# A change to a kernel

A Trainium2 kernel in raw Bass. Each change is traced through the code before it is run; then its result is given, and at the end why.

## The inputs

The reference program's inputs, by name, type and shape:

~~~text
x: float32 [32, 256, 256]
adj: float32 [32, 256, 256]
nodemask: float32 [32, 256]
L0_gnn_W: float32 [256, 512]
L1_gnn_W1: float32 [512, 256]
L1_gnn_b1: float32 [512]
L1_gnn_gamma: float32 [512]
L1_gnn_beta: float32 [512]
L1_gnn_W2: float32 [256, 512]
L1_gnn_b2: float32 [256]
L2_gnn_Wqk: float32 [256, 512]
L2_gnn_Wv: float32 [256, 256]
L3_gnn_Wv: float32 [256, 256]
L3_gnn_bv: float32 [256]
L3_gnn_aw: float32 [512, 1]
L3_gnn_ab: float32 [1]
L3_gnn_Wk: float32 [3, 256, 256]
L3_gnn_bk: float32 [3, 256]
~~~

## The kernel

This version passes the check below. Parts that the changes do not touch are left out, as marked.

~~~python
import math
import concourse.bass as bass
from concourse import mybir
from contextlib import ExitStack
F32 = mybir.dt.float32
F32R = mybir.dt.float32r
ALU = mybir.AluOpType
ACT = mybir.ActivationFunctionType
AX = mybir.AxisListType
P = 128
B, N, F = 32, 256, 256
KN = N // P
KF = F // P
H1 = 512
KH = H1 // P
NO = N + 2
RING = 4
FILL = 4
ENDS_FIRST, ENDS_LAST = 0, 2
EPS_DEG, EPS_LN, EPS_SUM = 1e-6, 1e-5, 1e-12
TINY = 1.2e-38
SLOPE = 0.2
class Batch:
    def __init__(self, number):
        self.c = number
        self.is_first = number == 0
    def follows(self, n):
        return self.c >= n
    def at_ends(self):
        return self.c < ENDS_FIRST or self.c >= B - ENDS_LAST
    def number(self):
        return self.c
    def count(self, n, k):
        return self.c * n + k
    def done(self):
        return self.c + 1
    def before(self, d=0):
        return self.c - d
    def slot(self, ring):
        return self.c % ring
    def dma_done(self, ring):
        return 16 * (self.c // ring + 1)
class Step:
    def __init__(self, sem, k, n):
        self.sem, self.k, self.n = sem, k, n
    def done(self, b):
        return b.count(self.n, self.k + 1)
class Norm:
    def __init__(self, name, sb, sem, chain, t, s_t, var=None):
        def col(what):
            return sb(f"{name}_{what}", [P, KN])
# ... lines 52 to 60 left out
def steps_of(eng, stages, fill, drain):
    for stage, *norm, n in fill:
        stage(*norm, *batch(n))
    for t in range(FILL, B):
        for stage, *norm, skew in stages:
            if 0 <= t - skew < B:
                stage(*norm, Batch(t - skew))
    for stage, *norm, n in drain:
        stage(*norm, Batch(B + n))
def batch(n):
    return () if n is None else (Batch(n),)
def resnorm_kernel(nc, at_d, xt_d, xm_d, w_l0_d, w1_d, w2_d, wqk_d, wv2_d, w3_d, wv3_d,
                   aw_d, cols_d, b2_d, bk_d, ab_d, ident_d, out_d):
    ctx = ExitStack()
    with ctx:
        def sb(name, shape, dt=F32):
            return ctx.enter_context(nc.sbuf_tensor(name, shape, dt))
        def sem(name):
            return ctx.enter_context(nc.semaphore(name))
        def sems(names):
            return [sem(n) for n in names.split()]
# ... lines 82 to 141 left out
        z3 = y01[:, :, F:2 * F]
        al = sb("al", [P, KN, N])
        alh, all_ = sb("alh", [P, KN, N], F32R), sb("all", [P, KN, N], F32R)
        rsum, rrec = sb("rsum", [P, KN]), sb("rrec", [P, KN])
        z3h, z3l = sb("z3h", [P, KN, F], F32R), sb("z3l", [P, KN, F], F32R)
        xo = sb("xo", [P, 2, KN, F])
        def over(tile, k):
            return tile.rearrange("p a b -> p (a b)").rearrange("p (k f) -> p k f", k=k)
        def slots(tile):
            return tile[:, 0:2, :, :].rearrange("p a b c -> p a (b c)")
# ... lines 152 to 156 left out
        bank = [ctx.enter_context(nc.psum_tensor(f"bank{i}", [P, 512], F32)) for i in range(8)]
        A0, B0, A1, B1, A2, B2, A3, B3 = bank
        DN_ROWS = A0[:, N:2 * N]
        SLOPE_EXPS = B3[:, N:2 * N], B3[:, 0:N]
        def tiles(ps, n=KN, w=F):
            return ps[:, 0:n * w].rearrange("p (m f) -> p m f", f=w)
        def f(ap):
            return ap.bitcast(F32)
        def chain(name, n):
            s = sem(name)
            return [Step(s, k, n) for k in range(n)]
# ... lines 168 to 181 left out
        stored = [sem(f"stored{i}") for i in range(2)]
# ... lines 183 to 214 left out
        s_y01mm, s_y01, s_y0b, s_p2mm, s_z3 = sems(
            "y01_done y01_ready y0b_ready p2_done z3_ready")
        s_z3h, s_z3l, s_p1mm, s_r3, s_t3 = sems(
            "z3h_ready z3l_ready p1_done r3_ready t3_ready")
        s_xo = sem("out_ready")
        s_r1h2 = sem("r1h_half_ready")
        s_mu, s_mq, s_var = chain("hidden_var_step", 3)
        HIDDEN = 4
# ... lines 223 to 231 left out
        def mask_of(b, m):
            return xm[:, b.slot(RING), KN * F + m:KN * F + m + 1]
        def ready(eng, s, b):
            if isinstance(s, Step):
                eng.wait_ge(s.sem, s.done(b))
            else:
                eng.wait_ge(s, b.done())
        def reuse(eng, s, b):
            if b.follows(1):
                eng.wait_ge(s, b.before())
# ... lines 242 to 244 left out
        def _(sp):
            def load_at(b):
                sp.dma_start(at[:, b.slot(RING), :, :], at_d[b.number(), :, :, :]).then_inc(at_in[b.slot(RING)], 16)
            def load_xt(b):
                sp.dma_start(xt[:, b.slot(2), :, :], xt_d[b.number(), :, :, :]).then_inc(xt_in[b.slot(2)], 16)
            def load_xm(b):
                sp.dma_start(xm[:, b.slot(RING), :], xm_d[b.number(), :, :]).then_inc(xm_in[b.slot(RING)], 16)
            parameters = (
                ((w0_raw, w_l0_d),),
                ((cols[:, :], cols_d), (w2_raw[:, :, :], w2_d), (w1_raw, w1_d), (b2_half[:, :], b2_d)),
                ((wqk_raw, wqk_d), (l2_raw[:, :, F:2 * F], wv2_d)),
                ((aw_raw[:, :, :], aw_d), (wv3_raw, wv3_d), (w3_raw[:, :, 0:3 * F], w3_d), (bk_raw, bk_d),
                 (ab_b[:, :], ab_d)))
            def load_parameters(n):
                for dst, src in parameters[n]:
                    sp.dma_start(dst, src).then_inc(w_in[n], 16)
            def load_ident():
                sp.dma_start(ident[:, :], ident_d).then_inc(ident_in, 16)
            def load_w0():
                load_parameters(0)
            def load_w1_w2():
                load_parameters(1)
            def load_l2():
                load_parameters(2)
            def load_l3():
                load_parameters(3)
            def load_x(b):
                if b.follows(2):
                    sp.wait_ge(s_x0tl, b.before(1))
                load_xt(b)
                if b.follows(RING):
                    sp.wait_ge(s_w2, b.before(RING - 1))
                    sp.wait_ge(s_x2ml, b.before(RING - 1))
                load_xm(b)
            def load_adj(b):
                if b.follows(RING):
                    sp.wait_ge(s_al, b.before(RING - 1))
                load_at(b)
            def store(b):
                sp.wait_ge(s_xo, b.count(KN, KN))
                sp.dma_start(out_d[b.number(), :, :, :], xo[:, b.slot(2), :, :]).then_inc(stored[b.slot(2)], 16)
            stages = [(load_x, 0), (load_adj, 1), (store, 6)]
            fill = [
                (load_w0, None), (load_adj, 0), (load_x, 0), (load_adj, 1), (load_ident, None), (load_w1_w2, None),
                (load_adj, 2), (load_l3, None), (load_l2, None), (load_x, 1), (load_x, 2), (load_x, 3),
            ]
            drain = [
                (store, -6), (load_adj, -1), (store, -5), (store, -4), (store, -3), (store, -2), (store, -1),
            ]
            steps_of(sp, stages, fill, drain)
            for s in stored:
                sp.wait_ge(s, 16 * B // 2)
        @block.tensor
        def _(pe):
            def mm(out, lhs, rhs, start, stop):
                return nc.tensor.matmul(out, lhs, rhs, start=start, stop=stop)
            def product(out, lhs, rhs, k_tiles, rhs_last=False, low_ready=None):
                last_terms = [(1, 0), (0, 1)] if rhs_last else [(0, 1), (1, 0)]
                for n, (l, r) in enumerate([(0, 0)] + last_terms):
                    if n == 2 and low_ready:
                        low_ready()
                    for k in range(k_tiles):
                        last = mm(out, lhs(k)[l], rhs(k)[r], n == 0 and k == 0, n == 2 and k == k_tiles - 1)
                return last
            def at_first(m, wait):
                return wait if m == 0 else None
            def cut(m):
                return slice(m * P, (m + 1) * P)
            def spread(out, column):
                return nc.tensor.transpose(out, column.to_broadcast([P, P]), ident[:, :])
            def transposes(ps, src, s_src, b):
                for m in range(KN):
                    pe.wait_ge(s_src, b.count(KN, m + 1))
                    for k in range(KF):
                        last = nc.tensor.transpose(tiles(ps)[:, k, cut(m)], src[:, m, cut(k)], ident[:, :])
                return last
            def sums_g():
                pe.wait_ge(c_gamma, 1)
                pe.wait_ge(s_memset, 1)
                for k in range(KH):
                    last = mm(A1[:, 0:F], ones[:, :], g_raw[:, k, :], k == 0, k == KH - 1)
                last.then_inc(c_mean, 1)
            def beta_w2():
                pe.wait_ge(c_beta, 1)
                pe.wait_ge(w_in[1], 16 * n_parameters[1])
                for k in range(KH):
                    last = mm(B1[:, 0:F], beta_b[:, k, :], w2_raw[:, k, :], k == 0, k == KH - 1)
                last.then_inc(c_c2mm, 1)
            def qk():
                pe.wait_ge(w_in[2], 16 * n_parameters[2])
                for m in range(KF):
                    for k in range(KF):
                        last = mm(tiles(A2)[:, m, :], wqk_raw[:, k, cut(m)], wqk_raw[:, KF + k, :], k == 0, k == KF - 1)
                last.then_inc(c_m, 1)
            def wva():
                pe.wait_ge(w_in[3], 16 * n_parameters[3])
                for m in range(KF):
                    for k in range(KF):
                        last = mm(A3[:, 2 * m:2 * m + 2], wv3_raw[:, k, cut(m)], aw_raw[:, k, :], k == 0, k == KF - 1)
                last.then_inc(c_u, 1)
            def bva():
                pe.wait_ge(c_bv, 1)
                pe.wait_ge(w_in[3], 16 * n_parameters[3])
                for k in range(KF):
                    last = mm(B3[:, 0:2], bv_b[:, k, :], aw_raw[:, k, :], k == 0, k == KF - 1)
                last.then_inc(c_e, 1)
            def first(b, s, n=1):
                if b.is_first:
                    pe.wait_ge(s, n)
# ... lines 354 to 373 left out
            def l0_dn_rows(b):
                first(b, ident_in, 16)
                ready(pe, s_dnv, b)
                ready(pe, s_sl, b)
                for m in range(KN):
                    last = spread(DN_ROWS[:, cut(m)], dnv[:, b.slot(RING), m:m + 1])
                last.then_inc(s_dntr, 1)
# ... lines 381 to 427 left out
            def l1_y(b):
                h = b.slot(2)
                ready(pe, s_uh, b)
                for m in range(KN):
                    last = product(tiles(A1)[:, m, :], lambda k: (ssh[:, h, k, cut(m)], ssl[:, h, k, cut(m)]),
                                   lambda k: (uh[:, k, :], ul[:, k, :]), KN, True,
                                   at_first(m, lambda: ready(pe, s_ul, b)))
                last.then_inc(s_ymm, 1)
            def l2_tr(b):
                first(b, c_m2)
                reuse(pe, s_esum, b)
                transposes(A2, x2[:, b.slot(2), :, :], s_x2, b).then_inc(s_x2tr, 1)
# ... lines 440 to 448 left out
            def l2_v(b):
                ready(pe, s_q, b)
                for m in range(KN):
                    last = product(tiles(B2)[:, m, :], lambda k: (x2th[:, k, cut(m)], x2tl[:, k, cut(m)]),
                                   lambda k: (w2h[:, k, F:2 * F], w2l[:, k, F:2 * F]), KF)
                last.then_inc(s_v2mm, 1)
            def l2_agg(b):
                s = b.slot(RING)
                ready(pe, s_x2mh, b)
                ready(pe, s_x2tl, b)
                for m in range(KN):
                    last = product(tiles(A2)[:, m, :], lambda k: (ath[:, s, k, cut(m)], atl[:, s, k, cut(m)]),
                                   lambda k: (x2mh[:, k, :], x2ml[:, k, :]), KN, True,
                                   at_first(m, lambda: ready(pe, s_x2ml, b)))
                last.then_inc(s_aggmm, 1)
            def l2_w_rows(b):
                ready(pe, s_w2, b)
                for m in range(KN):
                    last = spread(A2[:, cut(m)], wdot[:, m:m + 1])
                last.then_inc(s_wtr, 1)
            def l3_tr(b):
                transposes(B2, x3[:, b.slot(2), :, :], s_x3, b).then_inc(s_x3tr, 1)
            def l3_y2(b):
# ... lines 472 to 474 left out
                for m, ps in enumerate((B3, A3)):
                    last = product(ps[:, 0:NO], lambda k: (x3th[:, k, cut(m)], x3tl[:, k, cut(m)]),
                                   lambda k: (w3h[:, k, 2 * F:3 * F + 2], w3l[:, k, 2 * F:3 * F + 2]), KF,
                                   low_ready=at_first(m, lambda: ready(pe, s_x3tl, b)))
                    last.then_inc(s_y2mm, 1)
            def l3_si_rows(b):
                ready(pe, s_sji, b)
                pe.wait_ge(s_y2l, b.count(KN, 1))
                for m in range(KN):
                    last = spread(B3[:, cut(m)], sji[:, m, 1:2])
                last.then_inc(s_sitr, 1)
            def l3_y01(b):
                pe.wait_ge(s_y2l, b.count(KN, KN))
                ready(pe, s_sji, b)
                for m, ps in enumerate((A3, B3)):
                    if m == 1:
                        ready(pe, s_el, b)
                    last = product(ps[:, :], lambda k: (x3th[:, k, cut(m)], x3tl[:, k, cut(m)]),
                                   lambda k: (w3h[:, k, 0:2 * F], w3l[:, k, 0:2 * F]), KF)
                    last.then_inc(s_y01mm, 1)
            def l3_p2(b):
                ready(pe, s_alh, b)
                pe.wait_ge(s_y2l, b.count(KN, KN))
                for m, ps in enumerate((A3, B3)):
                    pe.wait_ge(s_y01, b.count(KN, m + 1))
                    last = product(ps[:, 0:NO], lambda k: (alh[:, k, cut(m)], all_[:, k, cut(m)]),
                                   lambda k: (y2h[:, k, :], y2l[:, k, :]), KN,
                                   low_ready=at_first(m, lambda: ready(pe, s_all, b)))
                last.then_inc(s_p2mm, 1)
            def l3_p1(b):
                ready(pe, s_z3h, b)
                for m in range(KN):
                    last = product(tiles(A3)[:, m, :], lambda k: (alh[:, k, cut(m)], all_[:, k, cut(m)]),
                                   lambda k: (z3h[:, k, :], z3l[:, k, :]), KN, True,
                                   at_first(m, lambda: ready(pe, s_z3l, b)))
                last.then_inc(s_p1mm, 1)
            stages = [
                (l2_w_rows, 3), (l1_v, 2), (l0_dn_rows, 1), (l3_y01, 4), (l0_y, 0), (l3_p2, 4), (l1_sx, 1),
                (l1_y, 2), (l0_az, 0), (l3_tr, 3), (l3_p1, 4), (l1_r, 1), (l2_tr, 2), (l3_y2, 3), (l1_s, 0),
                (l2_q, 2), (l2_agg, 2), (l3_si_rows, 3), (l2_v, 2),
            ]
            fill = [
                (l0_y, 0), (l0_az, 0), (sums_g, None), (beta_w2, None), (l1_s, 0), (qk, None), (l0_dn_rows, 0),
                (wva, None), (l0_y, 1), (l1_sx, 0), (l0_az, 1), (l1_r, 0), (bva, None), (l1_s, 1), (l1_v, 0),
                (l0_dn_rows, 1), (l0_y, 2), (l1_y, 0), (l1_sx, 1), (l0_az, 2), (l1_r, 1), (l2_tr, 0), (l1_s, 2),
                (l2_q, 0), (l2_agg, 0), (l2_v, 0), (l2_w_rows, 0), (l1_v, 1), (l0_dn_rows, 2), (l0_y, 3),
                (l1_sx, 2), (l1_y, 1), (l0_az, 3), (l3_tr, 0), (l1_r, 2), (l2_tr, 1), (l3_y2, 0), (l1_s, 3),
                (l2_q, 1), (l2_agg, 1), (l3_si_rows, 0), (l2_v, 1),
# ... lines 523 to 533 left out
        def _(act):
            def copy(out, src, **kw):
                return nc.scalar.activation(out, src, ACT.Identity, **kw)
            def normalise(n, out, s_out, b):
                ready(act, norms[n].s_shift, b)
                for m in range(KN):
                    copy(out[:, m, :], norms[n].t[:, m, :], bias=norms[n].shift[:, m:m + 1],
                         scale=norms[n].rs[:, m:m + 1]).then_inc(s_out, 1)
            def high_w0():
                act.wait_ge(w_in[0], 16 * n_parameters[0])
                copy(w0h[:, :, :], w0_raw).then_inc(c_w0h, 1)
            def high_w1():
                act.wait_ge(w_in[1], 16 * n_parameters[1])
                copy(w1h[:, :, :], w1_raw).then_inc(c_w1h, 1)
            def high_g():
                act.wait_ge(c_gc, 1)
                copy(gh[:, :, 0:F], g_raw[:, :, :]).then_inc(c_gh, 1)
            def high_w2():
                act.wait_ge(c_m2, 1)
                act.wait_ge(w_in[2], 16 * n_parameters[2])
                copy(w2h[:, :, :], l2_raw[:, :, :]).then_inc(c_w2h, 1)
            def high_w3():
                act.wait_ge(c_u3, 1)
                act.wait_ge(w_in[3], 16 * n_parameters[3])
                copy(w3h[:, :, :], w3_raw[:, :, :]).then_inc(c_w3h, 1)
            def l0_split_x(b):
                act.wait_ge(xt_in[b.slot(2)], b.dma_done(2))
                if b.follows(1):
                    act.wait_ge(s_y0mm, b.count(KN, 0))
                copy(x0th[:, :, :], xt[:, b.slot(2), :, :]).then_inc(s_x0th, 1)
            def l0_split_at(b):
                s = b.slot(RING)
                act.wait_ge(at_in[s], b.dma_done(RING))
                copy(ath[:, s, :, :], at[:, s, :, :]).then_inc(s_ath, 1)
            def l0_z(b):
                for m, ps in enumerate((A0, B0)):
# ... lines 570 to 574 left out
                    copy(zh[:, m, 0:F], ps[:, F:2 * F])
                    copy(t0[:, m, :], ps[:, 0:F]).then_inc(s_zh, 1)
            def l0_x1(b):
                reuse(act, s_x1b, b)
                reuse(act, s_x1l, b)
                normalise(0, x1, s_x1, b)
            def l0_x1h(b):
                act.wait_ge(s_x1, b.count(KN, KN))
                reuse(act, s_sxmm, b)
                copy(x1h[:, :, :], x1[:, :, :]).then_inc(s_x1h, 1)
            def l1_sh(b):
                ready(act, s_smm, b)
                if b.follows(2):
                    act.wait_ge(s_ymm, b.before(1))
                for m, ps in enumerate((A0, B0)):
                    copy(ssh[:, b.slot(2), m, :], ps[:, 0:N]).then_inc(s_sh, 1)
            def l1_uh(b):
                ready(act, s_u, b)
                reuse(act, s_ymm, b)
                copy(uh[:, :, :], u[:, :, :]).then_inc(s_uh, 1)
            def l0_hbh(b):
                h = b.slot(2)
                ready(act, s_ht, b)
                ready(act, s_beh, b)
                reuse(act, s_smm, b)
                for k in range(KN):
                    last = copy(hbh[:, k, 0:N], f(ht[:, h, k, :]), scale=f(beh[:, k:k + 1]))
                last.then_inc(s_hbh, 1)
            def l0_dn_rows(b):
                ready(act, s_dntr, b)
                reuse(act, s_sxd, b)
                copy(dnr[:, :], DN_ROWS).then_inc(s_dnr, 1)
            def l0_hbl(b):
                h = b.slot(2)
                ready(act, s_ht, b)
                ready(act, s_bel, b)
                reuse(act, s_smm, b)
                for k in range(KN):
                    last = copy(hbl[:, k, 0:N], f(ht[:, h, k, :]), scale=bel[:, k:k + 1])
                last.then_inc(s_hbl, 1)
            def l1_sxh(b):
                ready(act, s_sxd, b)
                if b.follows(1):
                    act.wait_ge(s_rmm, b.count(2, 0))
                copy(sxh[:, :, :], tiles(B1)).then_inc(s_sxh, 1)
            def l1_r1(b):
                for m in range(KH):
                    if m % 2 == 0:
                        act.wait_ge(s_rmm, b.count(2, m // 2 + 1))
                    ps = tiles((A1, B1)[m // 2])[:, m % 2, :]
                    last = nc.scalar.activation(ps, ps, ACT.Relu, bias=b1c[:, m:m + 1])
                    if m % 2:
                        last.then_inc(s_r1, 1)
# ... lines 628 to 635 left out
            def l1_r1h(b):
                reuse(act, s_vmm, b)
                for m in range(2):
                    act.wait_ge(s_r1, b.count(2, m + 1))
                    copy(r1h[:, 2 * m:2 * m + 2, :], tiles((A1, B1)[m])).then_inc(s_r1h2, 1)
            def l1_x2(b):
                normalise(1, x2[:, b.slot(2), :, :], s_x2, b)
            def l1_x2mh(b):
                act.wait_ge(s_x2, b.count(KN, KN))
                reuse(act, s_aggmm, b)
                for m in range(KN):
                    last = copy(x2mh[:, m, :], x2[:, b.slot(2), m, :], scale=mask_of(b, m))
                last.then_inc(s_x2mh, 1)
            def l2_x2th(b):
                ready(act, s_x2tr, b)
                reuse(act, s_v2mm, b)
                copy(x2th[:, :, :], tiles(A2)).then_inc(s_x2th, 1)
            def l2_q(b):
                ready(act, s_qmm, b)
                reuse(act, s_w2, b)
                copy(qv[:, :, 0:F], tiles(B2)).then_inc(s_q, 1)
            def l2_exp(b):
                ready(act, s_nmx, b)
                nc.scalar.activation(ew[:, :], wdot[:, :], ACT.Exp, bias=nmx[:, 0:1], scale=-1.0)
                nc.scalar.activation(ejunk[:, :], A2[:, 0:N], ACT.Exp, bias=nmx[:, 0:1], scale=-1.0,
                                     accum_out=esum[:, 0:1]).then_inc(s_esum, 1)
            def l2_x3(b):
                normalise(2, x3[:, b.slot(2), :, :], s_x3, b)
            def l3_x3th(b):
                ready(act, s_x3tr, b)
                if b.follows(1):
                    act.wait_ge(s_y01mm, b.count(KN, 0))
                copy(x3th[:, :, :], tiles(B2)).then_inc(s_x3th, 1)
            def l3_y2h(b):
                reuse(act, s_p2mm, b)
                for m, ps in enumerate((B3, A3)):
                    act.wait_ge(s_y2mm, b.count(KN, m + 1))
                    copy(y2h[:, m, 0:F], ps[:, 0:F]).then_inc(s_y2h, 1)
            def l3_exps(b):
                ready(act, s_sitr, b)
                reuse(act, s_all, b)
                for m in range(KN):
                    nc.scalar.activation(al[:, m, :], B3[:, 0:N], ACT.Exp, bias=sji[:, m, 0:1])
                for m, half in enumerate(SLOPE_EXPS):
                    last = nc.scalar.activation(half, B3[:, 0:N], ACT.Exp, bias=sjs[:, m:m + 1], scale=SLOPE)
                last.then_inc(s_ee, 1)
            def l3_alh(b):
                ready(act, s_al, b)
                reuse(act, s_p1mm, b)
                copy(alh[:, :, :], al[:, :, :]).then_inc(s_alh, 1)
            def l3_y01(b):
                reuse(act, s_z3l, b)
                if b.follows(1):
                    act.wait_ge(s_xo, b.count(KN, 0))
                for m, ps in enumerate((A3, B3)):
                    act.wait_ge(s_y01mm, b.count(KN, m + 1))
                    copy(y01[:, m, :], ps[:, :]).then_inc(s_y01, 1)
            def l3_z3h(b):
                ready(act, s_z3, b)
                reuse(act, s_p1mm, b)
                copy(z3h[:, :, :], z3).then_inc(s_z3h, 1)
            def l3_out(b):
                if b.follows(2):
                    act.wait_ge(stored[b.slot(2)], b.dma_done(2) - 16)
                normalise(3, xo[:, b.slot(2), :, :], s_xo, b)
            stages = [
                (l0_x1, 2), (l3_alh, 5), (l0_dn_rows, 2), (l0_x1h, 2), (l3_y01, 5), (l0_split_at, 1), (l1_uh, 3),
                (l0_z, 1), (l2_x3, 4), (l3_z3h, 5), (l0_split_x, 0), (l1_sxh, 2), (l0_hbh, 1), (l3_x3th, 4),
                (l0_hbl, 1), (l1_x2, 3), (l1_r1, 2), (l2_x2th, 3), (l1_x2mh, 3), (l3_y2h, 4), (l1_r1h, 2),
                (l1_sq, 2), (l2_q, 3), (l1_sh, 1), (l3_exps, 4), (l2_exp, 3), (l3_out, 5),
            ]
            nc.scalar.preload_act_table_set("natural_log_exp_and_others")
            fill = [
# ... lines 709 to 731 left out
        def _(dve):
            v = nc.vector
            def row_stats(n, b):
                ready(dve, norms[n].s_t, b)
                for m in range(KN):
                    last = v.bn_stats(norms[n].bn[:, m, :], norms[n].t[:, m, :])
                last.then_inc(norms[n].s_bn, 1)
            def mean_var(n, b):
                dve.wait_ge(s_memset, 1)
                ready(dve, norms[n].s_bn, b)
                for m in range(KN):
                    last = v.bn_aggr(norms[n].mv[:, m, :], norms[n].bn[:, m, :])
                last.then_inc(norms[n].s_mv.sem, 1)
            def shift(n, b):
                ready(dve, norms[n].s_rs, b)
                for m in range(KN):
                    last = v.tensor_scalar(norms[n].shift[:, m:m + 1], norms[n].mv[:, m, 0:1], norms[n].rs[:, m:m + 1],
                                           -1.0, ALU.mult, ALU.mult)
                last.then_inc(norms[n].s_shift.sem, 1)
            def low(out, whole, high):
                return v.tensor_tensor(out, whole, f(high), ALU.subtract)
            def constants_0():
                v.memset(ones[:, :], 1.0)
                v.memset(root[:, :], -0.5)
                for t, val in ((zh, 1.0), (zl, 0.0), (y2h, 1.0), (y2l, 0.0), (gh, 1.0), (gl, 0.0), (hbl, 0.0)):
                    v.memset(f(t[:, :, F:NO]), val)
                v.memset(eps_quarter[:, :], EPS_LN / 4)
                v.memset(eps_ln[:, :], EPS_LN).then_inc(s_memset, 1)
            def low_w0():
                dve.wait_ge(c_w0h, 1)
                low(w0l[:, :, :], w0_raw, w0h[:, :, :]).then_inc(c_w0, 1)
            def gamma_w2():
                dve.wait_ge(w_in[1], 16 * n_parameters[1])
                for k in range(KH):
                    last = v.tensor_scalar(g_raw[:, k, :], w2_raw[:, k, :], gammac[:, k:k + 1], 0.5, ALU.mult, ALU.mult)
                last.then_inc(c_gamma, 1)
            def beta_rows():
                dve.wait_ge(s_memset, 1)
                dve.wait_ge(w_in[1], 16 * n_parameters[1])
                for k in range(KH):
                    last = v.tensor_scalar(beta_b[:, k, :], ones[:, :], betac[:, k:k + 1], None, ALU.mult)
                last.then_inc(c_beta, 1)
            def bv_rows():
                dve.wait_ge(s_memset, 1)
                dve.wait_ge(w_in[1], 16 * n_parameters[1])
                for k in range(KF):
                    last = v.tensor_scalar(bv_b[:, k, :], ones[:, :], bvc[:, k:k + 1], None, ALU.mult)
                last.then_inc(c_bv, 1)
            def low_w1():
                dve.wait_ge(c_w1h, 1)
                low(w1l[:, :, :], w1_raw, w1h[:, :, :]).then_inc(c_w1, 1)
            def centre_g():
                dve.wait_ge(c_mean, 1)
                v.tensor_scalar(g_mean, A1[:, 0:F], 1.0 / H1, None, ALU.mult).then_inc(c_gmean, 1)
                dve.wait_ge(c_gmean, 1)
                dve.wait_ge(c_gamma, 1)
                for k in range(KH):
                    last = v.tensor_tensor(g_raw[:, k, :], g_raw[:, k, :], g_mean, ALU.subtract)
                last.then_inc(c_gc, 1)
            def beta_w2():
                dve.wait_ge(c_c2mm, 1)
                v.tensor_scalar(c2[:, :], B1[:, 0:F], 0.5, None, ALU.mult).then_inc(c_c2, 1)
            def scaled_qk():
                dve.wait_ge(c_m, 1)
                v.tensor_scalar(l2_raw[:, :, 0:F], tiles(A2), -float(F) ** -0.5, None, ALU.mult).then_inc(c_m2, 1)
            def wva():
                dve.wait_ge(c_u, 1)
                for m in range(KF):
                    last = v.tensor_copy(w3_raw[:, m, 3 * F:3 * F + 2], A3[:, 2 * m:2 * m + 2])
                last.then_inc(c_u3, 1)
            def biases():
# ... lines 803 to 809 left out
                v.tensor_tensor(bk_sum[:, :], bk_sum[:, :], bk_raw[:, 2, :], ALU.add)
                v.tensor_tensor(e_bias[:, :], e_const[:, 0:1], e_const[:, 1:2], ALU.add).then_inc(c_sum, 1)
                dve.wait_ge(c_sum, 2)
                v.tensor_tensor(e_bias[:, :], e_bias[:, :], ab_b[:, :], ALU.add).then_inc(c_sum, 1)
                dve.wait_ge(c_sum, 3)
                v.tensor_scalar(e_bias[:, :], e_bias[:, :], 0.5, None, ALU.mult).then_inc(c_bias, 1)
            def split_w2():
                dve.wait_ge(c_w2h, 1)
                low(w2l[:, :, :], l2_raw[:, :, :], w2h[:, :, :]).then_inc(c_w2, 1)
            def split_w3():
                dve.wait_ge(c_w3h, 1)
                low(w3l[:, :, :], w3_raw[:, :, :], w3h[:, :, :]).then_inc(c_w3, 1)
# ... lines 822 to 830 left out
            def l0_edge_floor(b):
                ready(dve, s_ht, b)
                for k in range(KN):
                    last = v.tensor_scalar(be0[:, k:k + 1], cnt[:, k:k + 1], 1.0, None, ALU.max)
                last.then_inc(s_cntmax.sem, 1)
            def l0_edge_recip(b):
                ready(dve, s_cntmax, b)
                v.reciprocal(be[:, :], be0[:, :]).then_inc(s_be.sem, 1)
            def l0_edge_high(b):
                ready(dve, s_be, b)
                reuse(dve, s_hbh, b)
                for k in range(KN):
                    last = v.tensor_copy(beh[:, k:k + 1], be[:, k:k + 1])
                last.then_inc(s_beh.sem, 1)
            def l0_edge_low(b):
                ready(dve, s_beh, b)
                reuse(dve, s_hbl, b)
                for k in range(KN):
                    last = v.tensor_scalar(bel[:, k:k + 1], be[:, k:k + 1], f(beh[:, k:k + 1]), None, ALU.subtract)
                last.then_inc(s_bel.sem, 1)
            def l0_zl(b):
                for m, ps in enumerate((A0, B0)):
                    dve.wait_ge(s_zh, b.count(KN, m + 1))
                    last = low(zl[:, m, 0:F], ps[:, F:2 * F], zh[:, m, 0:F])
                last.then_inc(s_zl, 1)
            def l0_degree(b):
                ready(dve, s_azmm, b)
                for m, ps in enumerate((A0, B0)):
                    last = v.tensor_scalar(deg[:, m:m + 1], ps[:, F:F + 1], EPS_DEG, None, ALU.max)
                last.then_inc(s_deg.sem, 1)
            def l0_degree_recip(b):
                ready(dve, s_deg, b)
                v.reciprocal(rdeg[:, :], deg[:, :]).then_inc(s_rdeg.sem, 1)
            def l0_r(b):
                ready(dve, s_rdeg, b)
                for m, ps in enumerate((A0, B0)):
                    last = v.scalar_tensor_tensor(ps[:, 0:F], ps[:, 0:F], rdeg[:, m:m + 1], t0[:, m, :],
                                                  ALU.mult, ALU.add)
                last.then_inc(s_r0, 1)
# ... lines 870 to 877 left out
            def l0_dn(b):
                dve.wait_ge(s_sh, b.count(KN, KN))
                for m, ps in enumerate((A0, B0)):
                    last = v.tensor_reduce(dn[:, m:m + 1], ps[:, N:NO], AX.X, ALU.add)
                last.then_inc(s_dn.sem, 1)
            def l0_dn_floor(b):
                ready(dve, s_dn, b)
                for m in range(KN):
                    last = v.tensor_scalar(dmax[:, m:m + 1], dn[:, m:m + 1], TINY, None, ALU.max)
                last.then_inc(s_dmax.sem, 1)
            def l0_dn_recip(b):
                ready(dve, s_dmax, b)
                v.reciprocal(drec[:, :], dmax[:, :]).then_inc(s_drec.sem, 1)
            def l0_dnv(b):
                ready(dve, s_drec, b)
                for m in range(KN):
                    last = v.tensor_scalar(dnv[:, b.slot(RING), m:m + 1], dn[:, m:m + 1], 0.0, drec[:, m:m + 1], ALU.is_gt, ALU.mult)
                last.then_inc(s_dnv, 1)
            def l1_sl(b):
                if b.follows(2):
                    dve.wait_ge(s_ymm, b.before(1))
                for m, ps in enumerate((A0, B0)):
                    dve.wait_ge(s_sh, b.count(KN, m + 1))
                    last = low(ssl[:, b.slot(2), m, :], ps[:, 0:N], ssh[:, b.slot(2), m, :])
                last.then_inc(s_sl, 1)
            def l1_sx_degrees(b):
                ready(dve, s_sxmm, b)
                ready(dve, s_dnr, b)
                v.tensor_tensor(tiles(B1), tiles(B1), dnr[:, :].unsqueeze(1).to_broadcast([P, KF, N]),
                                ALU.mult).then_inc(s_sxd, 1)
            def l1_sxl(b):
                ready(dve, s_sxh, b)
                low(sxl[:, :, :], tiles(B1), sxh[:, :, :]).then_inc(s_sxl, 1)
            def l1_r1l(half, b):
                dve.wait_ge(s_r1h2, b.count(2, half + 1))
                dve.wait_ge(s_sq, b.count(2, half + 1))
                low(r1l[:, 2 * half:2 * half + 2, :], tiles((A1, B1)[half]),
                    r1h[:, 2 * half:2 * half + 2, :]).then_inc(s_r1l, 1)
            def l1_hidden_mean(b):
                ready(dve, s_vmm, b)
                for m, ps in enumerate((A1, B1)):
                    last = v.tensor_scalar(mu1[:, m:m + 1], ps[:, F:F + 1], 1.0 / H1, None, ALU.mult)
                last.then_inc(s_mu.sem, 1)
            def l1_hidden_mean_square(b):
                ready(dve, s_mu, b)
                for m in range(KN):
                    last = v.tensor_scalar(mq1[:, m:m + 1], mu1[:, m:m + 1], mu1[:, m:m + 1], None, ALU.mult)
                last.then_inc(s_mq.sem, 1)
            def l1_hidden_var(b):
                ready(dve, s_mq, b)
                for m, ps in enumerate((A1, B1)):
                    last = v.scalar_tensor_tensor(var1[:, m:m + 1], ps[:, NO:NO + 1], 1.0 / H1, mq1[:, m:m + 1],
                                                  ALU.mult, ALU.subtract)
                last.then_inc(s_var.sem, 1)
            def l1_hidden_var_floor(b):
                ready(dve, s_var, b)
                for m in range(KN):
                    last = v.tensor_scalar(vc1[:, m:m + 1], var1[:, m:m + 1], 0.0, EPS_LN, ALU.max, ALU.add)
                last.then_inc(norms[HIDDEN].s_mv.sem, 1)
# ... lines 937 to 945 left out
            def l1_t(b):
                ready(dve, s_ymm, b)
                ready(dve, s_x1b, b)
                for m in range(KN):
                    last = v.scalar_tensor_tensor(t1[:, m, :], tiles(A1)[:, m, :], dnv[:, b.slot(RING), m:m + 1],
                                                  t1[:, m, :], ALU.mult, ALU.add)
                last.then_inc(s_t1, 1)
            def l1_x2ml(b):
                ready(dve, s_x2mh, b)
                for m in range(KN):
                    last = v.scalar_tensor_tensor(x2ml[:, m, :], x2[:, b.slot(2), m, :], mask_of(b, m),
                                                  f(x2mh[:, m, :]), ALU.mult, ALU.subtract)
                last.then_inc(s_x2ml, 1)
            def l2_x2tl(b):
                ready(dve, s_x2th, b)
                low(x2tl[:, :, :], tiles(A2), x2th[:, :, :]).then_inc(s_x2tl, 1)
            def l2_w(b):
                ready(dve, s_aggmm, b)
                ready(dve, s_q, b)
                for m in range(KN):
                    last = v.scalar_tensor_tensor(qv[:, m, 0:F], tiles(A2)[:, m, :], mask_of(b, m), qv[:, m, 0:F],
                                                  ALU.mult, ALU.mult, accum_out=wdot[:, m:m + 1])
                last.then_inc(s_w2, 1)
            def l2_max(b):
                ready(dve, s_wtr, b)
                v.tensor_reduce(nmx[:, :], A2[:, 0:N], AX.X, ALU.min).then_inc(s_nmx, 1)
            def l2_sum_recip(b):
                ready(dve, s_esum, b)
                v.reciprocal(ercp[:, :], esum[:, :]).then_inc(s_ercp.sem, 1)
            def l2_softmax(b):
                ready(dve, s_ercp, b)
                for m in range(KN):
                    last = v.tensor_scalar(aw[:, m:m + 1], ew[:, m:m + 1], ercp[:, 0:1], None, ALU.mult)
                last.then_inc(s_a.sem, 1)
            def l2_t(b):
                ready(dve, s_a, b)
                ready(dve, s_v2mm, b)
                if b.follows(1):
                    dve.wait_ge(s_x3, b.count(KN, 0))
                for m in range(KN):
                    last = v.scalar_tensor_tensor(t2[:, m, :], tiles(B2)[:, m, :], aw[:, m:m + 1],
                                                  x2[:, b.slot(2), m, :], ALU.mult, ALU.add)
                last.then_inc(s_t2, 1)
            def l3_x3tl(b):
                ready(dve, s_x3th, b)
                low(x3tl[:, :, :], tiles(B2), x3th[:, :, :]).then_inc(s_x3tl, 1)
            def l3_sji(b):
# ... lines 993 to 995 left out
                for m, ps in enumerate((B3, A3)):
                    dve.wait_ge(s_y2h, b.count(KN, m + 1))
                    v.tensor_scalar(sji[:, m, :], ps[:, F:NO], e_bias[:, 0:1], None, ALU.add)
                    last = v.tensor_scalar(sjs[:, m:m + 1], ps[:, F:F + 1], e_bias[:, 0:1], SLOPE, ALU.add, ALU.mult)
                last.then_inc(s_sji, 1)
            def l3_y2l(b):
                for m, ps in enumerate((B3, A3)):
                    dve.wait_ge(s_y2h, b.count(KN, m + 1))
                    low(y2l[:, m, 0:F], ps[:, 0:F], y2h[:, m, 0:F]).then_inc(s_y2l, 1)
            def l3_leaky(b):
                ready(dve, s_ee, b)
                for m, half in enumerate(SLOPE_EXPS):
                    last = v.tensor_tensor(al[:, m, :], al[:, m, :], half, ALU.max)
                last.then_inc(s_el, 1)
            def l3_row_sum(b):
                ready(dve, s_p2mm, b)
                for m, ps in enumerate((A3, B3)):
                    last = v.tensor_scalar(rsum[:, m:m + 1], ps[:, F:F + 1], EPS_SUM, None, ALU.add)
                last.then_inc(s_rsum.sem, 1)
            def l3_row_recip(b):
                ready(dve, s_rsum, b)
                v.reciprocal(rrec[:, :], rsum[:, :]).then_inc(s_rrec.sem, 1)
            def l3_z3(b):
                ready(dve, s_rrec, b)
                for m, ps in enumerate((A3, B3)):
                    last = v.scalar_tensor_tensor(z3[:, m, :], ps[:, 0:F], rrec[:, m:m + 1], z3[:, m, :],
                                                  ALU.mult, ALU.add)
                last.then_inc(s_z3, 1)
            def l3_r(b):
                ready(dve, s_p1mm, b)
                ready(dve, s_y0b, b)
                for m in range(KN):
                    last = v.scalar_tensor_tensor(tiles(A3)[:, m, :], tiles(A3)[:, m, :], rrec[:, m:m + 1], t3[:, m, :],
                                                  ALU.mult, ALU.add)
                last.then_inc(s_r3, 1)
            def l3_t(b):
                ready(dve, s_r3, b)
                v.scalar_tensor_tensor(t3, tiles(A3), 0.0, x3[:, b.slot(2), :, :],
                                       ALU.max, ALU.add).then_inc(s_t3, 1)
            def l0_x1l(b):
                if b.at_ends():
                    ready(dve, s_x1h, b)
                    low(x1l[:, :, :], x1[:, :, :], x1h[:, :, :]).then_inc(s_x1l, 1)
            def l1_ul(b):
                if b.at_ends():
                    ready(dve, s_uh, b)
                    low(ul[:, :, :], u[:, :, :], uh[:, :, :]).then_inc(s_ul, 1)
            def l3_alpha(b):
                if b.at_ends():
                    ready(dve, s_el, b)
                    v.tensor_tensor(al[:, :, :], al[:, :, :], at[:, b.slot(RING), :, :], ALU.mult).then_inc(s_al, 1)
            def l3_all(b):
                if b.at_ends():
                    ready(dve, s_alh, b)
                    low(all_[:, :, :], al[:, :, :], alh[:, :, :]).then_inc(s_all, 1)
            def l3_z3l(b):
                if b.at_ends():
                    ready(dve, s_z3h, b)
                    low(z3l[:, :, :], z3, z3h[:, :, :]).then_inc(s_z3l, 1)
            stages = [
                (l2_max, 3), (l3_leaky, 4), (l0_dn, 1), (l2_sum_recip, 3), (l2_softmax, 3), (l3_alpha, 4),
                (l0_dn_floor, 1), (shift, 0, 1), (l0_dn_recip, 1), (l0_dnv, 1), (l2_t, 3), (l1_hidden_mean, 2),
                (l1_hidden_mean_square, 2), (row_stats, 2, 3), (l3_all, 4), (l1_hidden_var, 2), (mean_var, 2, 3),
                (l1_hidden_var_floor, 2), (l0_x1l, 1), (l0_h, 0), (l1_u, 2), (l0_edge_floor, 0), (l1_ul, 2),
                (l0_zl, 0), (l3_row_sum, 4), (l0_edge_recip, 0), (shift, 2, 3), (l3_row_recip, 4),
                (l0_edge_high, 0), (l3_z3, 4), (l0_edge_low, 0), (l1_sx_degrees, 1), (l3_z3l, 4), (l1_t, 2),
                (row_stats, 1, 2), (l0_degree, 0), (mean_var, 1, 2), (l0_degree_recip, 0), (l1_sxl, 1), (l0_r, 0),
                (shift, 1, 2), (l3_r, 4), (l0_t, 0), (l3_t, 4), (l3_x3tl, 3), (row_stats, 3, 4),
                (row_stats, 0, 0), (l2_x2tl, 2), (mean_var, 0, 0), (mean_var, 3, 4), (l1_x2ml, 2), (l3_sji, 3),
                (l3_y2l, 3), (l1_r1l, 0, 1), (l1_r1l, 1, 1), (l2_w, 2), (l1_sl, 0), (shift, 3, 4),
# ... lines 1066 to 1114 left out
        def _(pool):
            g = nc.gpsimd
            def l0_split_at(b):
                s = b.slot(RING)
                ready(pool, s_ath, b)
                g.tensor_tensor(atl[:, s, :, :], at[:, s, :, :], f(ath[:, s, :, :]), ALU.subtract).then_inc(s_atl, 1)
                ready(pool, s_atl, b)
                reuse(pool, s_smm, b)
                first, first_l = at[:, s, :, 0:1], f(atl[:, s, :, 0:1])
                g.tensor_tensor(hbh[:, :, N:N + 1], first, first_l, ALU.subtract)
                g.tensor_tensor(hbh[:, :, N + 1:NO], first, f(ath[:, s, :, 0:1]), ALU.subtract).then_inc(s_wcol, 1)
            def low(out, whole, high):
                return g.tensor_tensor(out, whole, f(high), ALU.subtract)
            def low_g():
                pool.wait_ge(c_gh, 1)
                low(gl[:, :, 0:F], g_raw[:, :, :], gh[:, :, 0:F]).then_inc(c_g, 1)
            def add_eps(n, b):
                if b.is_first:
                    pool.wait_ge(s_memset, 1)
                ready(pool, norms[n].s_mv, b)
                g.tensor_tensor(norms[n].va[:, :], norms[n].var, (eps_quarter if n == 1 else eps_ln)[:, :], ALU.add).then_inc(norms[n].s_va.sem, 1)
            def rstd(n, b):
                if b.is_first:
                    pool.wait_ge(s_memset, 1)
                ready(pool, norms[n].s_mv if n == HIDDEN else norms[n].s_va, b)
                g.tensor_tensor(norms[n].rs[:, :], norms[n].var if n == HIDDEN else norms[n].va[:, :], root[:, :],
                                ALU.pow).then_inc(norms[n].s_rs.sem, 1)
            def l0_hbl(b):
                ready(pool, s_hbh, b)
                low(hbl[:, :, :], hb[:, :, :], hbh[:, :, :]).then_inc(s_hbl, 1)
            def l0_split_x(b):
                ready(pool, s_x0th, b)
                low(x0tl[:, :, :], xt[:, b.slot(2), :, :], x0th[:, :, :]).then_inc(s_x0tl, 1)
            def l3_alpha(b):
                if not b.at_ends():
                    ready(pool, s_el, b)
                    g.tensor_tensor(al[:, :, :], al[:, :, :], at[:, b.slot(RING), :, :], ALU.mult).then_inc(s_al, 1)
            def l3_all(b):
                if not b.at_ends():
                    ready(pool, s_alh, b)
                    low(all_[:, :, :], al[:, :, :], alh[:, :, :]).then_inc(s_all, 1)
            def l3_z3l(b):
                if not b.at_ends():
                    ready(pool, s_z3h, b)
                    low(z3l[:, :, :], z3, z3h[:, :, :]).then_inc(s_z3l, 1)
            def l0_x1l(b):
                if not b.at_ends():
                    ready(pool, s_x1h, b)
                    low(x1l[:, :, :], x1[:, :, :], x1h[:, :, :]).then_inc(s_x1l, 1)
            def l1_ul(b):
                if not b.at_ends():
                    ready(pool, s_uh, b)
                    low(ul[:, :, :], u[:, :, :], uh[:, :, :]).then_inc(s_ul, 1)
            def l1_x1b(b):
                if b.is_first:
                    pool.wait_ge(c_bias, 1)
                pool.wait_ge(s_x1, b.count(KN, KN))
                if b.follows(1):
                    pool.wait_ge(s_x2, b.count(KN, 0))
                g.tensor_tensor(t1[:, :, :], x1[:, :, :], b2_half[:, :].unsqueeze(1).to_broadcast([P, KN, F]),
                                ALU.add).then_inc(s_x1b, 1)
            def l1_sumsq(b):
                pool.wait_ge(s_sq, b.count(2, 2))
                g.tensor_tensor(sq[:, 0:2, :], sq[:, 0:2, :], sq[:, 2:4, :], ALU.add).then_inc(s_sq2, 1)
                ready(pool, s_sq2, b)
                reuse(pool, s_vmm, b)
                g.tensor_tensor(sq1[:, :], sq[:, 0, :], sq[:, 1, :], ALU.add).then_inc(s_sq1, 1)
            def l3_y0b(b):
                if b.is_first:
                    pool.wait_ge(c_bias, 1)
                pool.wait_ge(s_y01, b.count(KN, KN))
                g.tensor_tensor(t3, t3, bk_sum[:, :].unsqueeze(1).to_broadcast([P, KN, F]), ALU.add).then_inc(s_y0b, 1)
            stages = [
                (l1_sumsq, 3), (l3_alpha, 5), (l3_all, 5), (add_eps, 2, 4), (rstd, HIDDEN, 3), (l0_x1l, 2),
# ... lines 1189 to 1210 left out
def kernel(x, adj, nodemask, L0_gnn_W, L1_gnn_W1, L1_gnn_b1, L1_gnn_gamma, L1_gnn_beta, L1_gnn_W2, L1_gnn_b2,
# ... lines 1212 to 1215 left out
    def rows(a):
        a = np.asarray(a)
        k = a.shape[-2] // P
        a = a.reshape(a.shape[:-2] + (k, P, a.shape[-1]))
        return np.ascontiguousarray(np.moveaxis(a, -3, -2))
    def column(a):
        return np.ascontiguousarray(np.asarray(a).reshape(-1, P).T)
# ... lines 1223 to 1247 left out
    args = [nc.dram_tensor(k, a.shape, mybir.dt.from_np(a.dtype), kind="ExternalInput").ap() for k, a in arrays.items()]
    args.append(nc.dram_tensor("out", (B, P, KN, F), F32, kind="ExternalOutput").ap())
# ... lines 1250 to 1254 left out
~~~

## The check

Each version is built for the chip and then run in the instruction-level simulator with its race detector on. The run must end, and the outputs must be finite and agree with the reference within bounds. A version can fail by a data race, a semaphore race, a deadlock, NaN or inf, wrong values, a read of memory that it has not written, or a refusal by the build. The simulator fills memory that was never written with NaN and refuses most reads of bytes that still belong to an earlier tile.

## Change 1, to the kernel above

~~~diff
--- before.py
+++ after.py
@@ -283,27 +283,33 @@
             def store(b):
                 sp.wait_ge(s_xo, b.count(KN, KN))
                 sp.dma_start(out_d[b.number(), :, :, :], xo[:, b.slot(2), :, :]).then_inc(stored[b.slot(2)], 16)
+            def store_tiles(b):
+                for m in range(KN):
+                    sp.wait_ge(s_xo, b.count(KN, m + 1))
+                    sp.dma_start(out_d[b.number(), :, m, :], xo[:, b.slot(2), m, :]).then_inc(stored[b.slot(2)], 16)
             stages = [(load_x, 0), (load_adj, 1), (store, 6)]
             fill = [
                 (load_w0, None), (load_adj, 0), (load_x, 0), (load_adj, 1), (load_ident, None), (load_w1_w2, None),
                 (load_adj, 2), (load_l3, None), (load_l2, None), (load_x, 1), (load_x, 2), (load_x, 3),
             ]
             drain = [
-                (store, -6), (load_adj, -1), (store, -5), (store, -4), (store, -3), (store, -2), (store, -1),
+                (store, -6), (load_adj, -1), (store, -5), (store, -4), (store, -3), (store, -2), (store_tiles, -1),
             ]
             steps_of(sp, stages, fill, drain)
-            for s in stored:
-                sp.wait_ge(s, 16 * B // 2)
+            sp.wait_ge(stored[0], 16 * B // 2)
+            sp.wait_ge(stored[1], 16 * (B // 2 + KN - 1))
         @block.tensor
         def _(pe):
             def mm(out, lhs, rhs, start, stop):
                 return nc.tensor.matmul(out, lhs, rhs, start=start, stop=stop)
-            def product(out, lhs, rhs, k_tiles, rhs_last=False, low_ready=None):
+            def product(out, lhs, rhs, k_tiles, rhs_last=False, low_ready=None, next_ready=None):
                 last_terms = [(1, 0), (0, 1)] if rhs_last else [(0, 1), (1, 0)]
                 for n, (l, r) in enumerate([(0, 0)] + last_terms):
                     if n == 2 and low_ready:
                         low_ready()
                     for k in range(k_tiles):
+                        if (n, k) == (0, 1) and next_ready:
+                            next_ready()
                         last = mm(out, lhs(k)[l], rhs(k)[r], n == 0 and k == 0, n == 2 and k == k_tiles - 1)
                 return last
             def at_first(m, wait):
@@ -500,14 +506,15 @@
                     last = product(ps[:, 0:NO], lambda k: (alh[:, k, cut(m)], all_[:, k, cut(m)]),
                                    lambda k: (y2h[:, k, :], y2l[:, k, :]), KN,
                                    low_ready=at_first(m, lambda: ready(pe, s_all, b)))
-                last.then_inc(s_p2mm, 1)
+                    last.then_inc(s_p2mm, 1)
             def l3_p1(b):
-                ready(pe, s_z3h, b)
+                pe.wait_ge(s_z3h, b.count(KN, 1))
                 for m in range(KN):
                     last = product(tiles(A3)[:, m, :], lambda k: (alh[:, k, cut(m)], all_[:, k, cut(m)]),
                                    lambda k: (z3h[:, k, :], z3l[:, k, :]), KN, True,
-                                   at_first(m, lambda: ready(pe, s_z3l, b)))
-                last.then_inc(s_p1mm, 1)
+                                   at_first(m, lambda: ready(pe, s_z3l, b)),
+                                   at_first(m, lambda: pe.wait_ge(s_z3h, b.count(KN, KN))))
+                    last.then_inc(s_p1mm, 1)
             stages = [
                 (l2_w_rows, 3), (l1_v, 2), (l0_dn_rows, 1), (l3_y01, 4), (l0_y, 0), (l3_p2, 4), (l1_sx, 1),
                 (l1_y, 2), (l0_az, 0), (l3_tr, 3), (l3_p1, 4), (l1_r, 1), (l2_tr, 2), (l3_y2, 3), (l1_s, 0),
@@ -667,7 +674,8 @@
                     act.wait_ge(s_y01mm, b.count(KN, 0))
                 copy(x3th[:, :, :], tiles(B2)).then_inc(s_x3th, 1)
             def l3_y2h(b):
-                reuse(act, s_p2mm, b)
+                if b.follows(1):
+                    act.wait_ge(s_p2mm, b.count(KN, 0))
                 for m, ps in enumerate((B3, A3)):
                     act.wait_ge(s_y2mm, b.count(KN, m + 1))
                     copy(y2h[:, m, 0:F], ps[:, 0:F]).then_inc(s_y2h, 1)
@@ -681,7 +689,8 @@
                 last.then_inc(s_ee, 1)
             def l3_alh(b):
                 ready(act, s_al, b)
-                reuse(act, s_p1mm, b)
+                if b.follows(1):
+                    act.wait_ge(s_p1mm, b.count(KN, 0))
                 copy(alh[:, :, :], al[:, :, :]).then_inc(s_alh, 1)
             def l3_y01(b):
                 reuse(act, s_z3l, b)
@@ -691,9 +700,11 @@
                     act.wait_ge(s_y01mm, b.count(KN, m + 1))
                     copy(y01[:, m, :], ps[:, :]).then_inc(s_y01, 1)
             def l3_z3h(b):
-                ready(act, s_z3, b)
-                reuse(act, s_p1mm, b)
-                copy(z3h[:, :, :], z3).then_inc(s_z3h, 1)
+                if b.follows(1):
+                    act.wait_ge(s_p1mm, b.count(KN, 0))
+                for k in range(KN):
+                    act.wait_ge(s_z3, b.count(KN, k + 1))
+                    copy(z3h[:, k, :], z3[:, k, :]).then_inc(s_z3h, 1)
             def l3_out(b):
                 if b.follows(2):
                     act.wait_ge(stored[b.slot(2)], b.dma_done(2) - 16)
@@ -1008,8 +1019,8 @@
                     last = v.tensor_tensor(al[:, m, :], al[:, m, :], half, ALU.max)
                 last.then_inc(s_el, 1)
             def l3_row_sum(b):
-                ready(dve, s_p2mm, b)
                 for m, ps in enumerate((A3, B3)):
+                    dve.wait_ge(s_p2mm, b.count(KN, m + 1))
                     last = v.tensor_scalar(rsum[:, m:m + 1], ps[:, F:F + 1], EPS_SUM, None, ALU.add)
                 last.then_inc(s_rsum.sem, 1)
             def l3_row_recip(b):
@@ -1018,13 +1029,12 @@
             def l3_z3(b):
                 ready(dve, s_rrec, b)
                 for m, ps in enumerate((A3, B3)):
-                    last = v.scalar_tensor_tensor(z3[:, m, :], ps[:, 0:F], rrec[:, m:m + 1], z3[:, m, :],
-                                                  ALU.mult, ALU.add)
-                last.then_inc(s_z3, 1)
+                    v.scalar_tensor_tensor(z3[:, m, :], ps[:, 0:F], rrec[:, m:m + 1], z3[:, m, :],
+                                           ALU.mult, ALU.add).then_inc(s_z3, 1)
             def l3_r(b):
-                ready(dve, s_p1mm, b)
                 ready(dve, s_y0b, b)
                 for m in range(KN):
+                    dve.wait_ge(s_p1mm, b.count(KN, m + 1))
                     last = v.scalar_tensor_tensor(tiles(A3)[:, m, :], tiles(A3)[:, m, :], rrec[:, m:m + 1], t3[:, m, :],
                                                   ALU.mult, ALU.add)
                 last.then_inc(s_r3, 1)
@@ -1050,7 +1060,7 @@
                     low(all_[:, :, :], al[:, :, :], alh[:, :, :]).then_inc(s_all, 1)
             def l3_z3l(b):
                 if b.at_ends():
-                    ready(dve, s_z3h, b)
+                    dve.wait_ge(s_z3h, b.count(KN, KN))
                     low(z3l[:, :, :], z3, z3h[:, :, :]).then_inc(s_z3l, 1)
             stages = [
                 (l2_max, 3), (l3_leaky, 4), (l0_dn, 1), (l2_sum_recip, 3), (l2_softmax, 3), (l3_alpha, 4),
@@ -1155,7 +1165,7 @@
                     low(all_[:, :, :], al[:, :, :], alh[:, :, :]).then_inc(s_all, 1)
             def l3_z3l(b):
                 if not b.at_ends():
-                    ready(pool, s_z3h, b)
+                    pool.wait_ge(s_z3h, b.count(KN, KN))
                     low(z3l[:, :, :], z3, z3h[:, :, :]).then_inc(s_z3l, 1)
             def l0_x1l(b):
                 if not b.at_ends():
~~~

### Trace

1. The hunks in the diff's order.
 - SP: new `store_tiles`, used only for batch 31. It issues two DMAs of `xo[:, 1, m, :]`, and the final waits become 16·16 on `stored[0]` and 16·17 on `stored[1]`.
 - PE `product`: new `next_ready` callback before the matmul (n, k) = (0, 1).
 - PE `l3_p2`, `l3_p1`: `s_p2mm` and `s_p1mm` rise per tile, 2 per batch. `l3_p1` starts on the first `s_z3h` of the batch. Banks A3 and B3.
 - ACT `l3_y2h`, `l3_alh`: reuse waits become `b.count(KN, 0)`.
 - ACT `l3_z3h`: two copies, one per k, each waiting on `s_z3` and raising `s_z3h`.
 - DVE `l3_row_sum`, `l3_z3`, `l3_r`: per-tile waits or increments on banks A3 and B3.
 - DVE and Pool `l3_z3l`: wait for `s_z3h` at `b.count(KN, KN)`.

2. Store counts. Batch 31 has slot 1. Odd batches 1 to 29 give 15 single stores, and batch 31 gives two: 17·16 = 272. `16 * (B // 2 + KN - 1)` = 16·17 = 272. Slot 0 has 16 stores, 256. Could a shared semaphore be met early, as the Trainium skill's DMA page warns for two DMAs in flight? The only wait after both are issued is for the full 272, which needs every increment. `l3_out(31)` waits `dma_done(2) - 16` = 240 before it raises `s_xo`, and the tile DMAs are issued only after `s_xo` reaches 63 and 64, so they cannot feed that 240. Tile 0 is read while ACT writes tile 1: disjoint bytes.

3. Counts on `s_p2mm`. Batch c ends at 2c + 2. `l3_y2h` waits for 2c, the whole previous batch: c = 1 gives 2, c = 31 gives 62. `l3_row_sum` waits 2c + 1 before reading A3 and 2c + 2 before reading B3. While it reads A3, PE may be writing B3 for m = 1. Those are separate banks, so the early read is clean.

4. Counts on `s_z3` and `s_z3h`. `l3_z3` raises `s_z3` once per m. `l3_z3h` waits 2c + 1, copies `z3[:, 0, :]`, then waits 2c + 2. DVE meanwhile updates `z3[:, 1, :]`, disjoint. Reuse of `z3h` waits `s_p1mm` at 2c, the complete previous batch. Both `l3_z3l` versions wait 2c + 2, so both halves of `z3h` exist when they read it.

5. Does the early start of `l3_p1` read an unwritten half or strike a busy bank? The first matmul has n = 0, k = 0 and reads `z3h[:, 0, :]` after 2c + 1. The next, k = 1, comes after `next_ready` waits 2c + 2. The low term waits `s_z3l` at n == 2. With `rhs_last` the n = 1 term is (1, 0): `all_` with `z3h`, already present; `s_all` was awaited in `l3_p2`. The first matmul writes A3 while DVE may still run `l3_z3` for m = 1, which reads B3. DVE's m = 0 read of A3 ended before `s_z3` reached 2c + 1. No bank is shared here, and no cycle arises: `l3_z3` and `l3_z3h` wait on nothing that follows this batch's `l3_p1`.

6. Who touches A3 after the new `s_p1mm` increment? In `l3_p1` both tiles go to `tiles(A3)[:, m, :]`. `tiles` views `ps[:, 0:n * w]`, so m = 0 is columns 0–255 and m = 1 is columns 256–511 of A3. That is 512 fp32, exactly one 2 KiB bank, on all 128 partitions.

7. `l3_r` was gated by the one increment after both tiles. Now it runs `dve.wait_ge(s_p1mm, b.count(KN, m + 1))`. For c = 0, m = 0 it waits for 1. PE reaches 1 after tile 0's six matmuls and goes straight on to tile 1's six, with no wait of any kind: `at_first` returns None for m = 1. DVE's `scalar_tensor_tensor` then reads and writes columns 0–255 of A3 while PE writes columns 256–511 of the same bank and the same four quadrants.

8. Does any other wait order the two? `ready(dve, s_y0b, b)` comes from Pool, which waits on `s_y01`, a PE result older than `l3_p1`. The DVE steps just before `l3_r` at one trip depend on PE work such as `s_ymm` (`l1_y`) and `s_azmm` (`l0_az`), both placed ahead of `l3_p1` in the PE list. `l1_sxl` needs `s_sxh`, whose ACT step waits `s_rmm` of the previous batch. None of the printed waits implies tile 1 is finished. In the other direction PE waits for nothing from `l3_r` between the tiles. The bodies of `l0_h`, `l0_t`, `l1_u` and `l3_y2` are partly left out; no printed line orders this pair.

9. Do disjoint columns make it harmless? The Trainium skill's PSUM page says a TensorE write and a VectorE read or write on one bank and quadrant collide even at disjoint columns, with no arbitration: an error, wrong reads and mostly dropped writes. The surrounding code respects that: `l3_sji` waits on `s_y2h` merely to read columns F:NO of a bank ACT is copying from. Matmul tile 1's start flag clears only bits, and tile 0 is complete, so accumulation itself is not harmed. The conflict is the bank.

10. The remaining place: `l3_alh` waits `s_p1mm` at 2c, all of the previous batch's readers of `alh`. Sound.

11. Weighing. Store totals, callback order and doubled counts all hold, and no wait is unreachable. The one fault is `l3_r` on tile 0 of A3 against `l3_p1` writing tile 1 of A3, unordered in every batch from the first. The forecast is an unordered access to one PSUM bank, which the race detector should report before values are compared.

Verdict before the run: it fails with a data race (chance of passing: 5 in 100).

### Result

The version failed with a data race.

~~~text
PsumBankConflict: PSUM bank conflict (core 0): DVE READ(bank6) and the earlier PE WRITE(bank6) both use PSUM bank 6, partitions 0-31, and nothing orders them: the earlier instruction is PE instruction #554 and engine DVE is only synchronized with PE instructions through #548.
Prior Instruction I-1055 :  PE Matmult out=[dt.float32@bank6_set+256:[[512, 128], [1, 256]]] in=[dt.float32r@z3l_set+256:[[512, 128], [1, 256]], dt.float32r@alh_set+384:[[512, 128], [1, 128]]] start_tensor_calc=False stop_tensor_calc=True tile_size=(128, 128) tile_position=(0, 0)  update:S[p1_done]++1
Current Instruction I-12744 : DVE TensorScalarPtr wait:S[p1_done]>=1 out=[dt.float32@bank6_set:[[512, 128], [1, 256]]] in=[dt.float32@bank6_set:[[512, 128], [1, 256]], dt.float32@rrec_set:[[2, 128], [1, 1]], dt.float32@y01_set:[[1024, 128], [1, 256]]] op0=AluOpType.mult reverse0=False op1=AluOpType.add reverse1=False apply_transpose=False is_tensor_scalar_addr=False is_scalar_tensor_tensor=True is_tensor_tensor_scan=False negate_second_output=False 
~~~

## Trying a fix

Step 7 found this fault: bank6 is A3, PE #548 ends tile 0, and #554 is tile 1's last matmul at `bank6_set+256`. DVE's `p1_done>=1` covers only #548; `l3_r` must wait for both tiles.

~~~diff
--- before.py
+++ after.py
@@ -1033,7 +1033,7 @@
                                            ALU.mult, ALU.add).then_inc(s_z3, 1)
             def l3_r(b):
+                dve.wait_ge(s_p1mm, b.count(KN, KN))
                 ready(dve, s_y0b, b)
                 for m in range(KN):
-                    dve.wait_ge(s_p1mm, b.count(KN, m + 1))
                     last = v.scalar_tensor_tensor(tiles(A3)[:, m, :], tiles(A3)[:, m, :], rrec[:, m:m + 1], t3[:, m, :],
                                                   ALU.mult, ALU.add)
~~~

With `b.count(KN, KN)` DVE enters A3 only after both tiles of that batch, whose increments still total two, so the wait is reachable: PE needs nothing from this `l3_r` to finish `l3_p1`. The other split waits use separate banks or disjoint SBUF halves, and the store totals remain 256 and 272. The remaining risk is a second fault in left-out lines, such as another wait on a semaphore whose count doubled. Chance of passing: 92 in 100.

The patched version passed the check.

The run confirms that no access the check reports is left. The patch was not run on a chip. It cures the fault: `l3_r` enters A3 only after both tiles. It gives up the overlap of `l3_r`'s tile 0 with PE's tile 1. One increment after the loop in `l3_p1`, with one-per-batch waits, would also do. More exactly, `p1_done>=1` covers every PE instruction through #548, which is all of tile 0.

## Why change 1 failed

The rule that decides is on the Trainium skill's PSUM page: two engines on one bank and quadrant at the same time collide even at disjoint columns. On a chip such an overlap raises `PSUM_COLLISION`.

Before the change, `l3_p1` raised `s_p1mm` once, after its loop, and `l3_r` waited for it with `ready(dve, s_p1mm, b)`. `l3_r` therefore touched A3 only when PE had finished both tiles.

The trace in hindsight. Step 7 decided it, with step 6's bank arithmetic and step 9's bank rule. One slip: step 8 calls `s_y01` "a PE result", but ACT's `copy(y01[:, m, :], ps[:, :])` raises it after waiting on `s_y01mm`. The conclusion stands, since that still precedes `l3_p1`.

Step 8 rests partly on left-out bodies; the message confirms that no order existed. The patched version keeps the split store, the early start of `l3_p1` and the per-tile increments of `s_p2mm`, `s_z3` and `s_p1mm`. Its pass therefore agrees with steps 2 to 5 and with step 10, the reuse counts on `s_p1mm` included. No second fault was named.

To carry over. When a completion count is split per tile so that a consumer on another engine can start early, check whether the tiles share a PSUM bank and quadrant. Within one bank and quadrant, disjoint columns do not separate the accesses of two engines among PE, ACT and DVE.
